# A change to a kernel

A Trainium2 kernel in Tile for eight cores. Each change is traced through the code before it is run; then its result is given, and at the end why.

## The inputs

From the reference program:

~~~python
kernel_name = 'mk_flamingo_gated_d1_seqx_r8_b4b61e'
~~~

The reference program's inputs, by name, type and shape, before any split over the cores:

~~~text
x: bfloat16 [16, 128, 128]
ctx_2048: bfloat16 [16, 128, 256]
mask_BxS2_fk1: bfloat16 [16, 128]
g_xattn: bfloat16 [1]
g_ffn: bfloat16 [1]
L0_xattn_W_src: bfloat16 [256, 256]
L0_xattn_b_src: bfloat16 [256]
L0_xattn_W_tgt: bfloat16 [128, 128]
L0_xattn_b_tgt: bfloat16 [128]
L0_xattn_W_out: bfloat16 [128, 256]
L0_xattn_b_out: bfloat16 [128]
L0_ffn_w1: bfloat16 [8, 352, 128]
L0_ffn_w2: bfloat16 [8, 128, 352]
L0_ffn_w3: bfloat16 [8, 352, 128]
L0_ffn_new_w1: bfloat16 [1, 352, 128]
L0_ffn_new_w2: bfloat16 [1, 128, 352]
L0_ffn_new_w3: bfloat16 [1, 352, 128]
L0_ffn_gate_weight: bfloat16 [8, 128]
L0_ffn_new_gate_weight: bfloat16 [1, 128]
L0_ffn_gate_bias: bfloat16 [1]
~~~

## The kernel

This version passes the check below.

~~~python
import concourse.bass as bass
import concourse.tile as tile
from concourse import mybir
BF = mybir.dt.bfloat16
F32 = mybir.dt.float32
F32R = mybir.dt.float32r
ALU = mybir.AluOpType
ACTF = mybir.ActivationFunctionType
AX = mybir.AxisListType
NEG = -1.0e30
def input_shard_spec():
    s = ("core_a", "core_b", "hbm")
    return {
        "x": (s, None, None),
        "ctx_2048": (s, None, None),
        "mask_BxS2_fk1": (s, None),
    }
class InOrder:
    def __init__(self, tc, eng):
        self.tc, self.eng = tc, eng
    def __getattr__(self, name):
        f = getattr(self.eng, name)
        def call(*a, **k):
            ins = f(*a, **k)
            self.tc.keep_in_program_order(ins)
            return ins
        return call
def kernel(tc, ins, outs):
    nc = tc.nc
    out = outs[0][:]
    ins = {k: v[tuple(slice(None) for _ in v.shape)] for k, v in ins.items()}
    NE, HID = 9, 352
    HO = (0, HID - 256, HID - 128)
    POOL, SP = nc.gpsimd, nc.sync
    PE, DVE, ACT = InOrder(tc, nc.tensor), InOrder(tc, nc.vector), InOrder(tc, nc.scalar)
    BS = [slice(0, 128), slice(128, 256)]
    with (
        tc.sbuf_pool(name="c", bufs=1) as cp,
        tc.sbuf_pool(name="hs", bufs=8) as hp,
        tc.psum_pool(name="px", bufs=1) as px,
        tc.psum_pool(name="ps", bufs=2) as pp,
        nc.allow_non_contiguous_dma(reason="small"),
    ):
        T = lambda shape, dt, name: cp.tile(shape, dt, name=name)
        P = lambda shape, dt, name: pp.tile(shape, dt, name=name, tag="b")
        two = lambda shape, dt, name: [T(shape, dt, f"{name}{b}") for b in range(2)]
        ACT.preload_act_table_set('natural_log_exp_and_others')
        x_sb = T([128, 2, 128], BF, "x_sb")
        SP.dma_start(out=x_sb[:], in_=ins["x"].rearrange("b t d -> t b d"))
        mrow = T([128, 256], BF, "mrow")
        nc.scalar.dma_start(out=mrow[:], in_=ins["mask_BxS2_fk1"].rearrange("b s -> (b s)").partition_broadcast(128))
        Ws = T([128, 2, 256], BF, "Ws")
        nc.scalar.dma_start(out=Ws[:], in_=ins["L0_xattn_W_src"].rearrange("(c o) f -> o c f", c=2))
        cn = T([128, 2, 256], BF, "cn")
        SP.dma_start(out=cn[:], in_=ins["ctx_2048"].rearrange("b s f -> s b f"))
        Wt = T([128, 128], BF, "Wt")
        SP.dma_start(out=Wt[:], in_=ins["L0_xattn_W_tgt"])
        gg = T([128, 2], BF, "gg")
        for k, nm in enumerate(("g_xattn", "g_ffn")):
            SP.dma_start(out=gg[:, k:k + 1], in_=ins[nm].partition_broadcast(128))
        Wo = T([128, 256], BF, "Wo")
        wn1 = T([128, HID], BF, "wn1")
        wn3 = T([128, HID], BF, "wn3")
        wn2 = T([128, 3, 128], BF, "wn2")
        w1T = T([128, 8 * HID], BF, "w1T")
        w3T = T([128, 8 * HID], BF, "w3T")
        w2T = T([128, 3, 8, 128], BF, "w2T")
        for wT, nm in ((w1T, "L0_ffn_w1"), (w3T, "L0_ffn_w3")):
            SP.dma_start_transpose(out=wT[:].unsqueeze(1),
                                   in_=ins[nm].rearrange("e h d -> (e h) d"))
        w2f = ins["L0_ffn_w2"].rearrange("e d h -> (e d) h")
        SP.dma_start_transpose(out=w2T[:, 0:1].rearrange("p c e d -> p c (e d)"), in_=w2f[:, 0:128])
        SP.dma_start_transpose(out=w2T[:, 1:3].rearrange("p c e d -> p c (e d)"), in_=w2f[:, HO[1]:HID])
        for wT, nm in ((wn1, "L0_ffn_new_w1"), (wn3, "L0_ffn_new_w3")):
            SP.dma_start_transpose(out=wT[:].unsqueeze(1), in_=ins[nm].rearrange("e h d -> (e h) d"))
        w2n = ins["L0_ffn_new_w2"].rearrange("e d h -> (e d) h")
        SP.dma_start_transpose(out=wn2[:, 0:1, :], in_=w2n[:, 0:128])
        SP.dma_start_transpose(out=wn2[:, 1:3, :], in_=w2n[:, HO[1]:HID])
        rows = T([1, 512], BF, "rows")
        gb = T([1, 16], BF, "gb")
        bmask = T([128, 8], F32, "bmask")
        ident = T([128, 128], BF, "ident")
        gates = T([16, 128], BF, "gates")
        POOL.memset(ident[:], 1.0)
        POOL.affine_select(out=ident[:], in_=ident[:], pattern=[[1, 128]], base=0,
                           channel_multiplier=-1, compare_op=ALU.is_equal, fill=0.0)
        POOL.dma_start(out=rows[:, 0:256], in_=ins["L0_xattn_b_src"].unsqueeze(0))
        POOL.dma_start(out=rows[:, 256:384], in_=ins["L0_xattn_b_tgt"].unsqueeze(0))
        POOL.dma_start(out=Wo[:], in_=ins["L0_xattn_W_out"])
        POOL.memset(bmask[:], 1.0)
        POOL.affine_select(out=bmask[:], in_=bmask[:], pattern=[[-16, 8]], base=0,
                           channel_multiplier=1, compare_op=ALU.is_ge, fill=0.0)
        POOL.affine_select(out=bmask[:], in_=bmask[:], pattern=[[16, 8]], base=15,
                           channel_multiplier=-1, compare_op=ALU.is_ge, fill=0.0)
        POOL.dma_start(out=rows[:, 384:512], in_=ins["L0_xattn_b_out"].unsqueeze(0))
        DVE.memset(gates[:], 0.0)
        POOL.dma_start(out=gates[0:8, :], in_=ins["L0_ffn_gate_weight"])
        POOL.dma_start(out=gates[8:9, :], in_=ins["L0_ffn_new_gate_weight"])
        DVE.memset(gb[:], 0.0)
        POOL.dma_start(out=gb[:, 8:9], in_=ins["L0_ffn_gate_bias"].unsqueeze(0))
        warm = T([128, 512], BF, "warm")
        DVE.memset(warm[:], 0.0)
        onesp = T([128, 128], BF, "onesp")
        DVE.memset(onesp[:], 1.0)
        ones = onesp[0:1, :]
        onesf = T([1, 128], F32, "onesf")
        DVE.memset(onesf[:], 1.0)
        ebase = T([128, 2], F32, "ebase")
        DVE.memset(ebase[:], 0.36787944117144233)
        mhalf = T([128, 1], F32, "mhalf")
        DVE.memset(mhalf[:], -0.5)
        epsc = T([128, 1], F32, "epsc")
        DVE.memset(epsc[:], 1e-5)
        vaug = two([128, 8, 17], BF, "vaug")
        DVE.memset(vaug[0][:], 1.0)
        DVE.memset(vaug[1][:], 1.0)
        identf = T([128, 128], F32, "identf")
        DVE.tensor_copy(identf[:], ident[:])
        negrow = T([128, 256], BF, "negrow")
        negcol = T([128, 2], F32, "negcol")
        emask = T([128, 2], F32, "emask")
        dm = two([128, 128], BF, "dm")
        tg = T([128, 2], F32, "tg")
        xn = two([128, 128], F32, "xn")
        xnT = two([128, 128], F32, "xnT")
        qT = two([128, 128], F32R, "qT")
        K2 = two([128, 2, 128], F32R, "K2")
        negmax = two([128, 8], BF, "negmax")
        pT = two([128, 8, 128], BF, "pT")
        uT = two([128, 128], F32, "uT")
        cw = two([128, NE], F32, "cw")
        x1nT = two([128, 128], BF, "x1nT")
        x1nTf = two([128, 128], F32, "x1nTf")
        gateT = T([128, 16], F32, "gateT")
        WkT = T([128, 2, 128], BF, "WkT")
        ctxT = two([128, 256], BF, "ctxT")
        WvT = T([128, 2, 128], BF, "WvT")
        WtT = T([128, 128], F32, "WtT")
        WoT = T([128, 2, 128], F32, "WoT")
        bo = T([1, 128], F32, "bo")
        att = [px.tile([128, 512], F32, name=f"att{j}") for j in range(4)]
        x1w = [px.tile([128, 512], F32, name=f"x1_{b}") for b in range(2)]
        x1 = [t[:, 0:128] for t in x1w]
        def spin(n, w=512, start=True):
            for _ in range(n):
                PE.matmul(x1w[1][:, 512 - w:], warm[:, 0:128], warm[:, 0:w], start=start, stop=True,
                          skip_group_check=True)
        mvs = {}
        def ln1_stats(b):
            st = T([128, 6], F32, f"st{b}")
            DVE.bn_stats(st[:], x_sb[:, b, :])
            mv = T([128, 2], F32, f"mv{b}")
            DVE.bn_aggr(mv[:], st[:])
            rs = T([128, 1], F32, f"rs{b}")
            ACT.activation(rs[:], mv[:, 1:2], ACTF.Ln, bias=epsc[:])
            ACT.activation(rs[:], rs[:], ACTF.Exp, scale=-0.5)
            mvs[b] = (mv, rs)
        def ln1_apply(b):
            mv, rs = mvs[b]
            DVE.tensor_scalar(xn[b][:], x_sb[:, b, :], mv[:, 0:1], rs[:], ALU.subtract, ALU.mult)
        xp = {}
        def xnt(b):
            xp[b] = P([128, 128], F32, "xps")
            PE.transpose(xp[b][:], xn[b][:], identf[:])
        def xnt_out(b):
            DVE.tensor_copy(xnT[b][:], xp[b][:])
        qp = {}
        def qbias(b):
            qp[b] = P([128, 128], F32, "qps")
            PE.matmul(qp[b][:], rows[:, 256:384], ones, start=True, stop=False)
        def qproj(b):
            PE.matmul(qp[b][:], WtT[:], xnT[b][:], start=False, stop=True)
        def qout(b):
            qps = qp[b]
            DVE.tensor_tensor(qT[b][:], qps[:], mrow[:, BS[b]], ALU.mult)
        def mask_row(b, j):
            PE.matmul(att[j][:, 0:256].rearrange("p (a s) -> p a s", a=2), onesp[32 * j:32 * j + 1, :],
                      negrow[32 * j:32 * j + 1, BS[b]].unsqueeze(1).to_broadcast([1, 2, 128]),
                      start=True, stop=False, skip_group_check=True)
        def raw(b, j):
            r = slice(32 * j, 32 * j + 32)
            PE.matmul(att[j][:, 0:256].rearrange("p (a s) -> p a s", a=2), qT[b][r, :], K2[b][r, :, :],
                      start=False, stop=True, skip_group_check=True)
            for a in range(2):
                PE.matmul(att[j][:, 256 + a * 128:384 + a * 128], K2[b][r, a, :], qT[b][r, :],
                          start=False, stop=False, skip_group_check=True)
        def rowmax(b, j):
            DVE.tensor_reduce(negmax[b][:, 2 * j:2 * j + 2], att[j][:, 0:256].rearrange("p (a s) -> p a s", a=2),
                              AX.X, ALU.max, negate=True)
        def sub_exp(b, j):
            for a in range(2):
                h = 2 * j + a
                PE.matmul(att[j][:, 256 + a * 128:384 + a * 128],
                          negmax[b][:, h:h + 1].to_broadcast([128, 128]), ident[:],
                          start=False, stop=True, skip_group_check=True)
            ACT.activation(pT[b][:, 2 * j:2 * j + 2, :].rearrange("p a t -> p (a t)"),
                           att[j][:, 256:512], ACTF.Exp, bias=negcol[:, b:b + 1], scale=0.25)
        avs = {}
        def weigh(b, j):
            if j == 0:
                avs[b] = P([128, 8, 17], F32, "av")
            for h in (2 * j, 2 * j + 1):
                PE.matmul(avs[b][:, h, :], pT[b][:, h, :], vaug[b][:, h, :], start=True, stop=True)
        def resid_x(b):
            PE.matmul(x1[b], ident[:], x_sb[:, b, :], start=True, stop=False, skip_group_check=True)
            PE.matmul(x1[b], onesf[:], bo[:], start=False, stop=False, skip_group_check=True)
        def resid_w(b):
            PE.matmul(x1[b], xnT[b][:], WoT[:, 0, :], start=False, stop=False, skip_group_check=True)
        upd = two([128, 8, 16], F32, "upd")
        def normalize(b):
            rz = T([128, 8], F32, f"rz{b}")
            DVE.reciprocal(rz[:], avs[b][:, :, 16])
            DVE.tensor_tensor(upd[b][:], avs[b][:, :, 0:16], rz[:].unsqueeze(2).to_broadcast([128, 8, 16]), ALU.mult)
        def upd_turn(b):
            ups = P([128, 128], F32, "ups")
            PE.transpose(ups[:], upd[b][:].rearrange("p h j -> p (h j)"), identf[:])
            DVE.tensor_copy(uT[b][:], ups[:])
        def upd_out(b):
            PE.matmul(x1[b], uT[b][:], WoT[:, 1, :], start=False, stop=True, skip_group_check=True)
        def ln2_bn(b):
            st = T([128, 6], F32, f"st2{b}")
            DVE.bn_stats(st[:], x1[b])
            mvs[b] = st
        def ln2_aggr(b):
            mv = T([128, 2], F32, f"mv2{b}")
            DVE.bn_aggr(mv[:], mvs[b][:])
            mvs[b] = mv
        def ln2_rstd(b):
            mv = mvs[b]
            ve = T([128, 1], F32, f"ve{b}")
            DVE.tensor_scalar(ve[:], mv[:, 1:2], 1e-5, None, ALU.add)
            rs = T([128, 1], F32, f"rs2{b}")
            POOL.tensor_tensor(rs[:], ve[:], mhalf[:], ALU.pow)
            mvs[b] = (mv, rs)
        np_, x1ns = {}, {}
        def ln2_apply(b):
            mv, rs = mvs[b]
            x1ns[b] = T([128, 128], F32, f"x1n{b}")
            DVE.tensor_scalar(x1ns[b][:], x1[b], mv[:, 0:1], rs[:], ALU.subtract, ALU.mult)
        def ln2_turn(b):
            np_[b] = P([128, 128], F32, "nps")
            PE.transpose(np_[b][:], x1ns[b][:], identf[:])
        lpt = {}
        def logits(b):
            lps = lpt[b] = P([128, 16], F32, "lps")
            PE.matmul(lps[:, 0:NE], ones, gb[:, 0:NE], start=True, stop=False)
            PE.matmul(lps[:, 0:NE], x1nTf[b][:], gateT[:, 0:NE], start=False, stop=True)
        def route(b):
            lgt = T([128, NE], F32, f"lg{b}")
            DVE.tensor_copy(lgt[:], lpt[b][:, 0:NE])
            lg = lgt[:]
            m8 = T([128, 8], F32, f"m8{b}")
            DVE.max(m8[:], lg)
            en = T([128, 2], F32, f"en{b}")
            pw = POOL.tensor_tensor(en[:], ebase[:], m8[:, 0:2], ALU.pow)
            if b == 1:
                tc.hold_ready_signals([list(range(8))], behind=pw.ins)
            yield
            i12 = T([128, 2, NE], F32, f"i12{b}")
            for k in range(2):
                DVE.tensor_scalar(i12[:, k, :], lg, m8[:, k:k + 1], None, ALU.is_ge)
            yield
            a = T([128, 3], F32, f"a{b}")
            DVE.tensor_scalar(a[:, 0:2], en[:], 1.0, 3.0e35, ALU.add, ALU.min)
            yield
            t = T([128, 1], F32, f"t{b}")
            DVE.tensor_scalar(t[:], a[:, 1:2], 1e-20, 1.0, ALU.mult, ALU.add)
            DVE.tensor_tensor(a[:, 2:3], a[:, 1:2], a[:, 0:1], ALU.subtract)
            v = T([128, NE], F32, f"v{b}")
            DVE.tensor_scalar(v[:], i12[:, 1, :], a[:, 0:1], None, ALU.mult)
            yield
            den = T([128, 1], F32, f"den{b}")
            DVE.scalar_tensor_tensor(den[:], t[:], a[:, 0:1], a[:, 1:2], ALU.mult, ALU.add)
            DVE.scalar_tensor_tensor(v[:], i12[:, 0, :], a[:, 2:3], v[:], ALU.mult, ALU.add)
            yield
            r = T([128, 1], F32, f"r{b}")
            DVE.reciprocal(r[:], den[:])
            yield
            DVE.tensor_scalar(cw[b][:], v[:], r[:], tg[:, 1:2], ALU.mult, ALU.mult)
        live = {}
        def hidden(i, parts=(0, 1)):
            b, e = divmod(i, NE)
            for k in parts:
                hps = att[2 * (i % 2) + k][:, 0:384].rearrange("p (c t) -> p c t", c=3)
                wT, wn = ((w1T, wn1), (w3T, wn3))[k]
                for c in range(3):
                    w = wT[:, e * HID + HO[c]:e * HID + HO[c] + 128] if e < 8 else wn[:, HO[c]:HO[c] + 128]
                    PE.matmul(hps[:, c, :], w, x1nT[b][:], start=True, stop=True)
                live.setdefault(i, []).append(hps)
        def gate(i):
            h1, h3 = live[i]
            sl = hp.tile([128, 3, 128], BF, name="sl")
            ACT.activation(sl[:], h1, ACTF.Silu)
            H = hp.tile([128, 3, 128], BF, name="H")
            DVE.tensor_tensor(H[:], sl[:], h3, ALU.mult)
            live[i] = H
        def down(i):
            b, e = divmod(i, NE)
            H = live.pop(i)
            y = P([128, 128], F32, "y")
            for c in range(3):
                k = slice(0, HO[1] if c == 0 else 128)
                w = w2T[k, c, e, :] if e < 8 else wn2[k, c, :]
                PE.matmul(y[:], H[k, c, :], w, start=(c == 0), stop=(c == 2))
            ys = hp.tile([128, 128], BF, name="ys")
            if i in on_dve:
                DVE.tensor_scalar(ys[:], y[:], cw[b][:, e:e + 1], None, ALU.mult)
            else:
                ACT.activation(ys[:], y[:], ACTF.Copy, scale=cw[b][:, e:e + 1])
            live[i] = ys
        def acc(i):
            b, e = divmod(i, NE)
            PE.matmul(x1[b], ident[:], live.pop(i)[:], start=False, stop=True, skip_group_check=True)
        def keys(b):
            if b == 0:
                DVE.tensor_tensor(K2[b][:], kps[:, BS[b]].unsqueeze(1).to_broadcast([128, 2, 128]),
                                  emask[:].unsqueeze(2).to_broadcast([128, 2, 128]), ALU.mult)
                return
            for a in range(2):
                ACT.activation(K2[b][:, a, :], kps[:, BS[b]], ACTF.Copy, scale=emask[:, a:a + 1])
        def halves(ps, src, r):
            tp = ps.bitcast(BF)[:, 0:256].rearrange("p (c s) -> p c s", c=2)
            for c in range(2):
                PE.transpose(tp[:, c, :], src[:, r, c * 128:(c + 1) * 128], ident[:])
            return tp
        spin(6)
        ln1_stats(0)
        ln1_stats(1)
        for b in range(2):
            DVE.tensor_tensor(dm[b][:], ident[:], mrow[:, BS[b]], ALU.mult)
        ln1_apply(0)
        ln1_apply(1)
        DVE.tensor_scalar(negrow[:], mrow[:], 0.0, NEG, ALU.is_equal, ALU.mult)
        cps = [t[:, 0:256] for t in att[1:3]]
        for c in range(2):
            for r in range(2):
                PE.matmul(cps[c][:, BS[r]], cn[:, r, c * 128:(c + 1) * 128], dm[r][:], start=True, stop=True)
        xnt(0)
        tpk = halves(att[0][:], Ws, 0)
        wps = att[3][:].bitcast(BF)[:, 0:128]
        PE.transpose(wps, Wt[:], ident[:])
        mps = att[3][:, 256:258]
        for b in range(2):
            PE.matmul(mps[:, b:b + 1], mrow[0:1, BS[b]], ones[:, 0:1], start=True, stop=True)
        tpvt = P([128, 256], F32, "tpv")
        tpv = halves(tpvt[:], Ws, 1)
        ACT.activation(ctxT[0][:], cps[0], ACTF.Copy)
        ACT.activation(WkT[:], tpk, ACTF.Copy)
        ACT.activation(WtT[:], wps, ACTF.Copy)
        ACT.activation(WvT[:], tpv, ACTF.Copy)
        ACT.activation(tg[:], gg[:], ACTF.Exp, scale=2.0)
        DVE.tensor_copy(ctxT[1][:], cps[1])
        xnt_out(0)
        DVE.tensor_scalar(negcol[:], mps, 0.0, NEG, ALU.is_equal, ALU.mult)
        kps = x1w[0][:, 0:256]
        PE.matmul(kps, rows[:, 0:128], mrow[0:1, :], start=True, stop=False)
        qbias(0)
        for c in range(2):
            PE.matmul(kps, WkT[:, c, :], ctxT[c][:], start=False, stop=(c == 1))
        qproj(0)
        DVE.tensor_reduce(emask[:], bmask[:].rearrange("p (j a) -> p a j", a=2), AX.X, ALU.add)
        DVE.tensor_scalar(tg[:], tg[:], 1.0, None, ALU.add)
        keys(0)
        DVE.reciprocal(tg[:], tg[:])
        qout(0)
        DVE.tensor_scalar(tg[:], tg[:], -2.0, 1.0, ALU.mult, ALU.add)
        keys(1)
        for j in range(4):
            mask_row(0, j)
        xnt(1)
        xnt_out(1)
        wot = P([128, 2, 128], BF, "wo_ps")
        for c in range(2):
            PE.transpose(wot[:, c, :], Wo[:, c * 128:(c + 1) * 128], ident[:])
        ACT.activation(WoT[:], wot[:], ACTF.Copy, scale=tg[:, 0:1])
        DVE.tensor_scalar(bo[:], rows[:, 384:512], tg[0:1, 0:1], None, ALU.mult)
        for j in range(4):
            raw(0, j)
        vps = x1w[1][:, 0:256].rearrange("p (b o) -> p b o", b=2)
        for b in range(2):
            PE.matmul(vps[:, b, :], mrow[0:1, BS[b]], rows[:, 128:256], start=True, stop=False)
            for c in range(2):
                PE.matmul(vps[:, b, :], ctxT[c][:, BS[b]], WvT[:, c, :], start=False, stop=(c == 1))
        for b in range(2):
            ACT.activation(vaug[b][:, :, 0:16], vps[:, b, :].rearrange("p (h j) -> p h j", h=8), ACTF.Copy)
        qbias(1)
        rowmax(0, 0)
        sub_exp(0, 0)
        qproj(1)
        rowmax(0, 1)
        sub_exp(0, 1)
        resid_x(0)
        rowmax(0, 2)
        sub_exp(0, 2)
        resid_w(0)
        rowmax(0, 3)
        qout(1)
        sub_exp(0, 3)
        resid_x(1)
        gps = P([128, 16], BF, "gps")
        PE.transpose(gps[:], gates[:], ident[0:16, 0:16])
        DVE.tensor_copy(gateT[:], gps[:])
        resid_w(1)
        for j in range(4):
            weigh(0, j)
        normalize(0)
        for j in range(4):
            mask_row(1, j)
        for j in range(4):
            raw(1, j)
        rowmax(1, 0)
        spin(1, 256, False)
        upd_turn(0)
        spin(1, 256, False)
        sub_exp(1, 0)
        rowmax(1, 1)
        spin(1, 256, False)
        upd_out(0)
        rowmax(1, 2)
        ln2_bn(0)
        rowmax(1, 3)
        ln2_aggr(0)
        ln2_rstd(0)
        sub_exp(1, 1)
        spin(1, 256, False)
        sub_exp(1, 2)
        spin(2, 256, False)
        sub_exp(1, 3)
        ACT.preload_act_table_set('silu_and_others')
        spin(5, 256, False)
        ln2_apply(0)
        ln2_turn(0)
        spin(2, 256, False)
        DVE.tensor_copy(x1nT[0][:], np_[0][:])
        for j in range(4):
            weigh(1, j)
        normalize(1)
        DVE.tensor_copy(x1nTf[0][:], np_[0][:])
        hidden(0)
        upd_turn(1)
        hidden(1)
        logits(0)
        upd_out(1)
        yo = two([128, 128], BF, "yo")
        evs = two([64, 8, 256], BF, "every")
        N = 2 * NE
        r0, r1 = route(0), route(1)
        go0, go1 = (lambda: next(r0, None)), (lambda: next(r1, None))
        ahead = {
            2: [go0], 3: [go0], 4: [go0],
            6: [go1], 8: [go1], 9: [go1], 10: [go1],
        }
        behind = {
            0: [go0, lambda: ln2_bn(1)],
            1: [lambda: ln2_aggr(1), go0, lambda: ln2_rstd(1)],
            2: [go0, lambda: ln2_apply(1)],
            3: [go0, lambda: ln2_turn(1)],
            4: [lambda: ACT.activation(x1nTf[1][:], np_[1][:], ACTF.Copy),
                lambda: POOL.tensor_copy(x1nT[1][:], x1nTf[1][:])],
            5: [lambda: logits(1)],
            7: [go1], 8: [go1], 9: [go1],
        }
        turns = {5: [0], 6: [1, 2], 7: [3], 8: [4, 5], 9: [6, 7], 10: [8]}
        for i in range(NE, N):
            turns[i + 2] = [i]
        on_dve = {10, 12, 14, 16}
        def turn(i):
            more = 1 <= i and i + 1 < N
            if more:
                hidden(i + 1, (0,))
            early = more and i not in turns
            if early:
                hidden(i + 1, (1,))
            for f in ahead.get(i, ()):
                f()
            if i < N:
                gate(i)
            for f in behind.get(i, ()):
                f()
            for k in turns.get(i, ()):
                down(k)
            for k in turns.get(i - 1, ()):
                acc(k)
                if k == NE - 1:
                    send(0)
            if more and not early:
                hidden(i + 1, (1,))
        for i in range(7):
            turn(i)
        with tc.collective(replica_groups=[list(range(8))], shared_outs=[e[:] for e in evs], sems=2) as cc:
            def send(b):
                DVE.tensor_copy(yo[b][:], x1[b])
                inc = cc.remote_dma_broadcast_einops(evs[b][:], yo[b][:], remote_sem=cc.sems[b],
                                                     repeat="R (p j) f -> S p R (j f)", sizes=dict(p=64, j=2, f=128))
                cc.wait_inc(cc.sems[b], inc, acquire=[evs[b][:]])
                SP.dma_start(out=out.rearrange("(r b) (p j) d -> b p r (j d)", b=2, j=2)[b], in_=evs[b][:])
            for i in range(7, N + 4):
                turn(i)
            send(1)
~~~

## The check

Each version is built for the chip and then run in the instruction-level simulator with its race detector on. The run must end, and the outputs must be finite and agree with the reference within bounds. A version can fail by a data race, a semaphore race, a deadlock, NaN or inf, wrong values, a read of memory that it has not written, or a refusal by the build. The simulator fills memory that was never written with NaN and refuses most reads of bytes that still belong to an earlier tile. Tile gives a tile its slot at its first write; tiles of one tag take their slots in the order in which the code first writes them, while other ready work may be reordered; a deadlock over slots is found when the kernel is built.

## Change 1, to the kernel above

~~~diff
--- before.py
+++ after.py
@@ -31,12 +31,14 @@
     ins = {k: v[tuple(slice(None) for _ in v.shape)] for k, v in ins.items()}
     NE, HID = 9, 352
     HO = (0, HID - 256, HID - 128)
+    APOOL = InOrder(tc, nc.gpsimd)
     POOL, SP = nc.gpsimd, nc.sync
     PE, DVE, ACT = InOrder(tc, nc.tensor), InOrder(tc, nc.vector), InOrder(tc, nc.scalar)
     BS = [slice(0, 128), slice(128, 256)]
     with (
         tc.sbuf_pool(name="c", bufs=1) as cp,
         tc.sbuf_pool(name="hs", bufs=8) as hp,
+        tc.sbuf_pool(name="ys", bufs=14) as yp,
         tc.psum_pool(name="px", bufs=1) as px,
         tc.psum_pool(name="ps", bufs=2) as pp,
         nc.allow_non_contiguous_dma(reason="small"),
@@ -210,6 +212,7 @@
         def normalize(b):
             rz = T([128, 8], F32, f"rz{b}")
             DVE.reciprocal(rz[:], avs[b][:, :, 16])
+            yield
             DVE.tensor_tensor(upd[b][:], avs[b][:, :, 0:16], rz[:].unsqueeze(2).to_broadcast([128, 8, 16]), ALU.mult)
         def upd_turn(b):
             ups = P([128, 128], F32, "ups")
@@ -302,15 +305,19 @@
                 k = slice(0, HO[1] if c == 0 else 128)
                 w = w2T[k, c, e, :] if e < 8 else wn2[k, c, :]
                 PE.matmul(y[:], H[k, c, :], w, start=(c == 0), stop=(c == 2))
-            ys = hp.tile([128, 128], BF, name="ys")
             if i in on_dve:
-                DVE.tensor_scalar(ys[:], y[:], cw[b][:, e:e + 1], None, ALU.mult)
+                live[i] = y
             else:
-                ACT.activation(ys[:], y[:], ACTF.Copy, scale=cw[b][:, e:e + 1])
-            live[i] = ys
+                ys = yp.tile([128, 128], F32, name="ys")
+                ACT.activation(ys[:], y[:], ACTF.Copy)
+                live[i] = ys
+        def x1_out(b):
+            ACT.activation(tot[b][:], x1[b], ACTF.Copy)
         def acc(i):
             b, e = divmod(i, NE)
-            PE.matmul(x1[b], ident[:], live.pop(i)[:], start=False, stop=True, skip_group_check=True)
+            eng = DVE if i in on_dve else APOOL
+            o = yo[b] if e == NE - 1 else tot[b]
+            eng.scalar_tensor_tensor(o[:], live.pop(i)[:], cw[b][:, e:e + 1], tot[b][:], ALU.mult, ALU.add)
         def keys(b):
             if b == 0:
                 DVE.tensor_tensor(K2[b][:], kps[:, BS[b]].unsqueeze(1).to_broadcast([128, 2, 128]),
@@ -389,111 +396,122 @@
         qproj(1)
         rowmax(0, 1)
         sub_exp(0, 1)
-        resid_x(0)
         rowmax(0, 2)
         sub_exp(0, 2)
-        resid_w(0)
         rowmax(0, 3)
+        sub_exp(0, 3)
         qout(1)
-        sub_exp(0, 3)
-        resid_x(1)
         gps = P([128, 16], BF, "gps")
         PE.transpose(gps[:], gates[:], ident[0:16, 0:16])
-        DVE.tensor_copy(gateT[:], gps[:])
-        resid_w(1)
-        for j in range(4):
-            weigh(0, j)
-        normalize(0)
-        for j in range(4):
-            mask_row(1, j)
-        for j in range(4):
-            raw(1, j)
+        mask_row(1, 0)
+        raw(1, 0)
+        resid_x(0)
+        mask_row(1, 1)
+        raw(1, 1)
         rowmax(1, 0)
-        spin(1, 256, False)
-        upd_turn(0)
-        spin(1, 256, False)
+        weigh(0, 0)
+        weigh(0, 1)
+        mask_row(1, 2)
+        raw(1, 2)
         sub_exp(1, 0)
         rowmax(1, 1)
-        spin(1, 256, False)
+        weigh(0, 2)
+        weigh(0, 3)
+        sub_exp(1, 1)
+        rz0 = normalize(0)
+        next(rz0)
+        mask_row(1, 3)
+        raw(1, 3)
+        rowmax(1, 2)
+        next(rz0, None)
+        sub_exp(1, 2)
+        resid_w(0)
+        resid_x(1)
+        rowmax(1, 3)
+        upd_turn(0)
+        sub_exp(1, 3)
+        ACT.preload_act_table_set('silu_and_others')
+        resid_w(1)
         upd_out(0)
-        rowmax(1, 2)
         ln2_bn(0)
-        rowmax(1, 3)
+        for j in range(4):
+            weigh(1, j)
         ln2_aggr(0)
         ln2_rstd(0)
-        sub_exp(1, 1)
-        spin(1, 256, False)
-        sub_exp(1, 2)
-        spin(2, 256, False)
-        sub_exp(1, 3)
-        ACT.preload_act_table_set('silu_and_others')
-        spin(5, 256, False)
+        rz1 = normalize(1)
+        next(rz1)
+        next(rz1, None)
+        spin(4, 256, False)
+        upd_turn(1)
         ln2_apply(0)
         ln2_turn(0)
-        spin(2, 256, False)
+        upd_out(1)
         DVE.tensor_copy(x1nT[0][:], np_[0][:])
-        for j in range(4):
-            weigh(1, j)
-        normalize(1)
-        DVE.tensor_copy(x1nTf[0][:], np_[0][:])
+        ln2_bn(1)
+        ACT.activation(x1nTf[0][:], np_[0][:], ACTF.Copy)
         hidden(0)
-        upd_turn(1)
+        ln2_aggr(1)
+        ln2_rstd(1)
+        DVE.tensor_copy(gateT[:], gps[:])
+        logits(0)
         hidden(1)
-        logits(0)
-        upd_out(1)
         yo = two([128, 128], BF, "yo")
+        tot = two([128, 128], F32, "tot")
         evs = two([64, 8, 256], BF, "every")
         N = 2 * NE
         r0, r1 = route(0), route(1)
         go0, go1 = (lambda: next(r0, None)), (lambda: next(r1, None))
         ahead = {
-            2: [go0], 3: [go0], 4: [go0],
-            6: [go1], 8: [go1], 9: [go1], 10: [go1],
+            0: [go0, lambda: ln2_apply(1), lambda: ln2_turn(1)],
+            1: [lambda: DVE.tensor_copy(x1nT[1][:], np_[1][:]),
+                lambda: ACT.activation(x1nTf[1][:], np_[1][:], ACTF.Copy)],
         }
         behind = {
-            0: [go0, lambda: ln2_bn(1)],
-            1: [lambda: ln2_aggr(1), go0, lambda: ln2_rstd(1)],
-            2: [go0, lambda: ln2_apply(1)],
-            3: [go0, lambda: ln2_turn(1)],
-            4: [lambda: ACT.activation(x1nTf[1][:], np_[1][:], ACTF.Copy),
-                lambda: POOL.tensor_copy(x1nT[1][:], x1nTf[1][:])],
-            5: [lambda: logits(1)],
-            7: [go1], 8: [go1], 9: [go1],
+            0: [go0],
+            1: [go0, lambda: logits(1)],
+            2: [go0, lambda: x1_out(0)],
+            3: [go0, lambda: x1_out(1)],
+            4: [go0],
+            5: [go0],
+            6: [go1],
+            7: [go1],
+            8: [go1],
+            9: [go1],
+            10: [go1],
+            11: [go1],
+            12: [go1],
         }
-        turns = {5: [0], 6: [1, 2], 7: [3], 8: [4, 5], 9: [6, 7], 10: [8]}
-        for i in range(NE, N):
-            turns[i + 2] = [i]
-        on_dve = {10, 12, 14, 16}
+        on_dve = {16, 17}
+        LAG = 2
         def turn(i):
             more = 1 <= i and i + 1 < N
+            for f in ahead.get(i, ()):
+                f()
             if more:
                 hidden(i + 1, (0,))
-            early = more and i not in turns
-            if early:
-                hidden(i + 1, (1,))
-            for f in ahead.get(i, ()):
-                f()
             if i < N:
                 gate(i)
             for f in behind.get(i, ()):
                 f()
-            for k in turns.get(i, ()):
-                down(k)
-            for k in turns.get(i - 1, ()):
+            if i >= LAG:
+                down(i - LAG)
+                adds.append(i - LAG)
+            if more:
+                hidden(i + 1, (1,))
+            while adds and i >= (6 if adds[0] < NE else 13):
+                k = adds.pop(0)
                 acc(k)
                 if k == NE - 1:
                     send(0)
-            if more and not early:
-                hidden(i + 1, (1,))
+        adds = []
         for i in range(7):
             turn(i)
         with tc.collective(replica_groups=[list(range(8))], shared_outs=[e[:] for e in evs], sems=2) as cc:
             def send(b):
-                DVE.tensor_copy(yo[b][:], x1[b])
                 inc = cc.remote_dma_broadcast_einops(evs[b][:], yo[b][:], remote_sem=cc.sems[b],
                                                      repeat="R (p j) f -> S p R (j f)", sizes=dict(p=64, j=2, f=128))
                 cc.wait_inc(cc.sems[b], inc, acquire=[evs[b][:]])
                 SP.dma_start(out=out.rearrange("(r b) (p j) d -> b p r (j d)", b=2, j=2)[b], in_=evs[b][:])
-            for i in range(7, N + 4):
+            for i in range(7, N + LAG):
                 turn(i)
             send(1)
~~~

### Trace

1. The hunks in order.
 - `APOOL` is an in-order wrapper on GpSimd. `yp` is a pool with 14 slots.
 - `normalize` becomes a generator with one `yield`.
 - `down` copies `y` to a float32 `ys`, or keeps the PSUM tile `y` for `on_dve`.
 - `x1_out` copies `x1[b]` to `tot[b]`. `acc` becomes `scalar_tensor_tensor` over `tot`, ending in `yo`.
 - The attention of b=1 is interleaved with that of b=0. The `gateT` copy from `gps` moves down to `logits(0)`. Several `spin` calls go.
 - `ahead`, `behind`, `on_dve` and the lag change. `adds` gates `acc`. `send` loses its copy from `x1`.

2. Do the generators reach their ends? `route` has six `yield`s, so seven `next` calls are needed. `go0` is called in `ahead[0]` and in `behind` 0 to 5, seven calls, so `cw[0]` is written in turn 5. `go1` is called in `behind` 6 to 12, also seven, so `cw[1]` is written in turn 12. `acc` opens at turn 6 for b=0 and at turn 13 for b=1. Both `normalize` generators receive two calls, and the second writes `upd` before `upd_turn`.

3. The loop by hand.
 - Turn 0: `go0` and `ln2_apply(1)` run, then `gate(0)`; no `hidden`.
 - Turn 2: `hidden(3,(0,))`, `gate(2)`, `x1_out(0)`, `down(0)`.
 - Turn 6: `down(4)`, then `acc(0)` to `acc(4)`.
 - Turn 10: `down(8)`, `acc(8)` into `yo[0]`, `send(0)`.
 - Turn 13: `acc(9)`, `acc(10)`, `acc(11)`.
 - Turn 19, the last of `range(7, 20)`: `down(17)`, `acc(17)` into `yo[1]`, then `send(1)`.

 Nothing stays in `adds`. At most five `ys` are pending in program order, against 14 slots.

4. Is `tot` written before it is read? `x1_out(0)` and `x1_out(1)` stand in turns 2 and 3, after `upd_out(0)` and `upd_out(1)`; the first `acc` is in turn 6. `tot`, `yo`, `adds` and `on_dve` are all bound before the first call to `turn`. `acc` for e=0 to 7 writes `tot` in place, and e=8 reads it into `yo`. The residual stays in because `x1` contains it when copied.

5. Are the new operands legal? On GpSimd, `ys`, `cw`, `tot` and `yo` are all SBUF, so the ban on PSUM is kept. On VectorE, i=16 and 17 take `y` from PSUM and `tot` from SBUF: one tensor from PSUM, which the Trainium skill's PSUM page permits. Whether GpSimd takes `scalar_tensor_tensor` the Trainium skill does not say; elementwise work there is described as slower, not refused. That leaves a small risk of a build refusal.

6. Do successive in-place adds on GpSimd race? The skill's GPSIMD page warns that consecutive Pool instructions are no barrier between the eight cores. Here every partition reads only what the same partition wrote, so one core serves both. Tile also sees the read-after-write on `tot` and places the semaphores, including for the handover from `acc(15)` on GpSimd to `acc(16)` on VectorE.

7. PSUM tag `b` has two slots, and `gps` now lives long. After `gps` is written come av(0), ups(0), av(1), ups(1) and nps(0), all before `DVE.tensor_copy(gateT[:], gps[:])`. Can these run through one slot?
 - qps(1) ends at `qout(1)`, before av(0) is first written.
 - av(0) ends at the second `next(rz0, None)`, before `upd_turn(0)`.
 - ups(0) ends at its `uT` copy, before `weigh(1, 0)`.
 - av(1) ends at `next(rz1, None)`, before `upd_turn(1)`.
 - ups(1) ends in `upd_turn(1)`, before `ln2_turn(0)`.

 Each tile dies in program order before the next is born. A strict rotation would make ups(0) wait for the slot of `gps`, whose reader stands later on the in-order VectorE, and that would be a cycle. Tile, however, allocates from a pool of free slots at first write, so the slot that av(0) left can be taken.

8. The same question for lps(1). `logits(1)` writes it in turn 1, and its reader is the first `go1`, in turn 6. At turn 1 np(1) has been read by both copies in `ahead[1]`, and lps(0) by the first `go0` in turn 0, so slots are there. From turn 2 the tiles y(0) to y(3) pass one at a time through the other slot, each released by its ACT copy; y(4) follows `go1`. The ACT copy does not wait for `cw`, because the scaling moved to `acc`. That removes the possible wait on turn 5.

9. At the end, y(16) and y(17) stay in PSUM until `acc`. Turn 18 does `down(16)` then `acc(16)`, and turn 19 does the same for 17, so two slots are enough.

10. Queue order in the interleaved attention. TensorE issues raw(1,0), raw(1,1), weigh(0,0..1), raw(1,2), the `negmax` matmuls of (1,0), weigh(0,2..3), then those of (1,1). VectorE has `rowmax(1,0)` and `rowmax(1,1)` before the reciprocal that needs weigh(0,3). `rowmax(1,2)` follows that reciprocal and needs raw(1,2), already issued. `sub_exp(1,2)` follows `rowmax(1,2)`. No wait points forward.

11. Accumulation bits. `mask_row(1, j)` has `start=True` and clears bank `att[j]`; the earlier reader is `sub_exp(0, j)`, emitted before it, and Tile keeps that write-after-read order. `raw` then overwrites columns 256 to 511, and the `negmax` matmuls add. In `x1w[1]`, `resid_x(1)` clears the bank after `vaug` has read `vps`, and the remaining `spin(4, 256, False)` has no `start` and touches only columns 256 to 511. The sum of `x1[1]` survives. `resid_x(0)` follows `keys(1)`, the last reader of `kps`.

12. Moved reads. `gateT` is written just above `logits(0)`. `x1nTf[0]` comes from ACT before that, and `x1nTf[1]` in turn 1 before `logits(1)`. `mvs[1]` is overwritten by `ln2_bn(1)` only after `ln1_apply(1)`, and `mvs[0]` is untouched by it. In `hidden(i + 1, (0,))` before `gate(i)`, the bank belongs to `gate(i - 1)`, already emitted.

13. The collective. The first `go1`, with `hold_ready_signals`, still comes in turn 6, before the collective opens; `send(0)` is in turn 10, inside it. `yo[b]` is completed by the last `acc` before each broadcast. The two semaphores remain one per half. The instructions inside the broadcast are not printed, so nothing rests on them.

14. Weighing: no certain fault appears. The riskiest new access is the long hold of `gps` and lps(1) in a two-slot tag. It closes on free-slot allocation, together with `next(rz0, None)` standing before `upd_turn(0)` and the ACT copy in `down`. A slot deadlock would come first if that were wrong, then a refusal of the GpSimd instruction. The forecast is a pass.

Verdict before the run: it passes the check (chance of passing: 73 in 100).

### Result

The version was refused by the build.

~~~text
ValueError: I-586: Engine Pool is invalid for TensorScalarPtr instruction. Must be DVE. A scalar_tensor_tensor runs only on the Vector engine (DVE), and the compiler refuses the program. Use nc.vector.scalar_tensor_tensor
~~~

## Trying a fix

The message refuses a TensorScalarPtr instruction on engine Pool and names `scalar_tensor_tensor`, which must run on DVE. The changed `acc` sets `eng = DVE if i in on_dve else APOOL` and calls `eng.scalar_tensor_tensor`. `on_dve` is {16, 17}, so i=0 to 15 go to `APOOL`, the wrapper of `nc.gpsimd`. Step 5 of the trace raised this as a small risk only. No other printed line gives GpSimd this instruction. A repair must compute `ys * cw + tot` with a form that GpSimd takes. Sending all adds to `DVE` would undo the change's division of work. Two `tensor_tensor` calls keep it: the kernel already uses that form on `POOL` for `pow`, and `cw` can be broadcast as an ordinary operand, which also avoids a pointer scalar.

~~~diff
--- before.py
+++ after.py
@@ -316,7 +316,11 @@
         def acc(i):
             b, e = divmod(i, NE)
-            eng = DVE if i in on_dve else APOOL
+            src = live.pop(i)
             o = yo[b] if e == NE - 1 else tot[b]
-            eng.scalar_tensor_tensor(o[:], live.pop(i)[:], cw[b][:, e:e + 1], tot[b][:], ALU.mult, ALU.add)
+            if i in on_dve:
+                DVE.scalar_tensor_tensor(o[:], src[:], cw[b][:, e:e + 1], tot[b][:], ALU.mult, ALU.add)
+            else:
+                APOOL.tensor_tensor(src[:], src[:], cw[b][:, e:e + 1].to_broadcast([128, 128]), ALU.mult)
+                APOOL.tensor_tensor(o[:], src[:], tot[b][:], ALU.add)
         def keys(b):
             if b == 0:
~~~

GpSimd now receives only `tensor_tensor` for the adds, and all operands lie in SBUF. The product overwrites its own float32 `ys`, then is added to `tot`; each partition depends only on itself, and no tile is added. Adds 16 and 17 stay on VectorE with one PSUM tensor. Risks are the zero-step operand or the bf16 output on GpSimd, and a slot fault around `gps` or in the collective that the refusal hid. A pass is likelier. Chance of passing: 77 in 100.

The patched version passed the check.

The passing run confirms that the build takes both GpSimd `tensor_tensor` calls, with the broadcast `cw` operand and the bfloat16 `yo`, and that the refusal hid no second fault that the check finds in the patched version; the patched version was not run on a chip. The patch cures the fault for the check. Adds 0 to 15 stay on GpSimd, with two instructions for each of them in place of one.

## Why change 1 failed

The deciding rule comes from the message: `scalar_tensor_tensor` exists for the Vector engine only, whatever memory its operands lie in. Before the change, both of its calls stood in `route` on `DVE`, and the expert outputs were summed by TensorE into `x1[b]`, so no add went to GpSimd.

On a chip. The build refuses this version, so no program exists and nothing reaches a chip.

The trace in hindsight. Step 5 went wrong. It reached the deciding line and asked the right question, but for the GpSimd path it showed only that "`ys`, `cw`, `tot` and `yo` are all SBUF". Legal memory was taken as nearly settling a legal instruction. The step called the rest "a small risk of a build refusal" because elementwise work on that engine is described as slower, and step 14 then ranked a slot deadlock ahead of it and wrongly forecast a pass.

The printed code gave a reason for more doubt. In the passing kernel the compute calls on `POOL` are `tensor_tensor`, `tensor_copy`, `memset` and `affine_select`. The change was the first to ask GpSimd for this fused form.

The argument of step 6 could not be tested on the refused instruction. In the patched version the in-place product and the sum run on GpSimd, and the check reported no race. The counts in steps 2 and 3 hold: seven calls for each `route`, and `range(7, 20)` ending at turn 19. The slots of steps 7 to 9 caused no deadlock in the patched version either.

To carry over. When a change gives an instruction to another engine, check that the engine has that instruction at all, apart from whether it can reach the operands; `scalar_tensor_tensor` runs only on the Vector engine.
